# A change to a kernel

A Trainium2 kernel in Tile for eight cores. Each change is traced through the code before it is run; then its result is given, and at the end why.

## The inputs

From the reference program:

~~~python
kernel_name = 'mk_prb_d1_jaxref_r4_1d2902'
_drawn_inputs = setup_float32
def setup_float32(seed: int=0):
    np.random.seed(seed)
    _w = jnp.asarray
    def _L0_attn_setup():
        import jax, jax.numpy as jnp
        import numpy as np
        import math
        H = 512
        NH = 16
        HD = H // NH
        THETA = 10000.0
        def rotate_half(x):
            x1, x2 = (x[..., :HD // 2], x[..., HD // 2:])
            return jnp.concatenate((-x2, x1), axis=-1)
        def rope_tables(seq_len, dtype):
            inv_freq = 1.0 / THETA ** (np.arange(0, HD, 2, dtype=np.float32) / HD)
            t = np.arange(seq_len, dtype=np.float32)
            freqs = np.einsum('i,j->ij', t, inv_freq)
            emb = np.concatenate((freqs, freqs), axis=-1)
            return (jnp.asarray(np.cos(emb), dtype), jnp.asarray(np.sin(emb), dtype))
        key = jax.random.key(0)
        ks = jax.random.split(key, 5)
        B, S = (2, 512)
        scale = 1.0 / math.sqrt(H)
        return {'hidden_states': jax.random.normal(ks[0], (B, S, H), jnp.float32), 'Wq': jax.random.normal(ks[1], (H, H), jnp.float32) * scale, 'Wk': jax.random.normal(ks[2], (H, H), jnp.float32) * scale, 'Wv': jax.random.normal(ks[3], (H, H), jnp.float32) * scale, 'Wo': jax.random.normal(ks[4], (H, H), jnp.float32) * scale}
    _L0_attn_in = _L0_attn_setup()
    def _L0_ffn_setup():
        import jax, jax.numpy as jnp
        import numpy as np
        E = 64
        K = 4
        H = 512
        I = 384
        C = 64
        B, S = (1, 512)
        key = jax.random.key(0)
        ks = jax.random.split(key, 8)
        sh = 1.0 / np.sqrt(H).astype(np.float32)
        si = 1.0 / np.sqrt(I).astype(np.float32)
        return {'x': jax.random.normal(ks[0], (B, S, H), jnp.float32), 'w_router': jax.random.normal(ks[1], (E, H), jnp.float32) * sh, 'w_gate': jax.random.normal(ks[2], (E, H, I), jnp.float32) * sh, 'w_up': jax.random.normal(ks[3], (E, H, I), jnp.float32) * sh, 'w_down': jax.random.normal(ks[4], (E, I, H), jnp.float32) * si, 'w_sh_gate': jax.random.normal(ks[5], (H, I), jnp.float32) * sh, 'w_sh_up': jax.random.normal(ks[6], (H, I), jnp.float32) * sh, 'w_sh_down': jax.random.normal(ks[7], (I, H), jnp.float32) * si}
    _L0_ffn_in = _L0_ffn_setup()
    _d = {'L0_attn_hidden_states': _L0_attn_in['hidden_states'], 'L0_attn_Wq': _L0_attn_in['Wq'], 'L0_attn_Wk': _L0_attn_in['Wk'], 'L0_attn_Wv': _L0_attn_in['Wv'], 'L0_attn_Wo': _L0_attn_in['Wo'], 'L0_ffn_w_router': _L0_ffn_in['w_router'], 'L0_ffn_w_gate': _L0_ffn_in['w_gate'], 'L0_ffn_w_up': _L0_ffn_in['w_up'], 'L0_ffn_w_down': _L0_ffn_in['w_down'], 'L0_ffn_w_sh_gate': _L0_ffn_in['w_sh_gate'], 'L0_ffn_w_sh_up': _L0_ffn_in['w_sh_up'], 'L0_ffn_w_sh_down': _L0_ffn_in['w_sh_down']}
    _x0 = _d['L0_attn_hidden_states']
    _d['L0_attn_hidden_states'] = jax.random.normal(jax.random.fold_in(jax.random.key(0), 1), (8, 512, 512), dtype=_x0.dtype)
    del _x0
    return _d
def setup_float32(seed=0):
    import zlib
    import numpy as np
    out = dict(_drawn_inputs(seed))
    spreads = {}
    factors = {}
    for name, (base, spread) in spreads.items():
        noise = np.random.default_rng([zlib.crc32(name.encode()), seed]).standard_normal(out[name].shape)
        drawn = base * np.exp(spread * noise) if base else spread * noise
        out[name] = jnp.asarray(drawn.astype(out[name].dtype))
    for name, factor in factors.items():
        out[name] = (out[name] * factor).astype(out[name].dtype)
    return out
def setup_inputs():
    return {k: jnp.asarray(v).astype(jnp.bfloat16) for k, v in setup_float32(0).items()}
~~~

## The kernel

This version passes the check below.

~~~python
from contextlib import ExitStack
import numpy as np
import ml_dtypes
import concourse.bass as bass
from concourse import mybir
from concourse.libnrt import ArmIdentity, get_dma_mask_from_physical
BF = mybir.dt.bfloat16
F32 = mybir.dt.float32
I32 = mybir.dt.int32
AF = mybir.ActivationFunctionType
OP = mybir.AluOpType
AX = mybir.AxisListType
GROUPS = [list(range(8))]
CORES = ("core_a", "core_b", "hbm")
H, S, NH, HD, E, I, C = 512, 512, 16, 32, 64, 384, 64
EPS = 1e-5
SCALE = 1.0 / float(np.sqrt(HD))
BIG = 1e6
SAFE = 60.0
def input_shard_spec():
    return {
        "L0_attn_Wq": (CORES, None),
        "L0_attn_Wk": (CORES, None),
        "L0_attn_Wv": (CORES, None),
        "L0_attn_Wo": (CORES, None),
        "L0_ffn_w_gate": (CORES, None, None),
        "L0_ffn_w_up": (CORES, None, None),
        "L0_ffn_w_down": (CORES, None, None),
    }
def _tables():
    inv = 1.0 / 10000.0 ** (np.arange(0, HD, 2, dtype=np.float32) / HD)
    fr = np.einsum("i,j->ij", np.arange(S, dtype=np.float32), inv)
    emb = np.concatenate((fr, fr), axis=-1)
    cos, sin = np.cos(emb).T, np.sin(emb).T
    t = {}
    t["ident"] = np.eye(128)
    t["cos"] = np.tile(cos, (4, 1))
    t["sin"] = np.tile(sin, (4, 1))
    rot = np.zeros((128, 128))
    for g in range(4):
        for i in range(16):
            rot[g * 32 + i, g * 32 + 16 + i] = -1.0
            rot[g * 32 + 16 + i, g * 32 + i] = 1.0
    t["rotT"] = rot.T
    t["before"] = np.triu(np.ones((128, 128)), 1)
    t["ones"] = np.ones((128, 128))
    be = np.arange(64)
    pre = ((be[:, None] % 8) == (be[None, :] % 8)) & (be[:, None] // 8 < be[None, :] // 8)
    t["pre"] = np.concatenate([pre.astype(np.float32), np.zeros((64, 64))], axis=0)
    cm = np.full((64, 8, 64), BIG)
    for p in range(64):
        cm[p, p % 8] = np.arange(64)
    t["cmat"] = np.concatenate([cm.reshape(64, 512), np.zeros((64, 512))], axis=0)
    nrm = np.zeros((128, 108))
    for p in range(128):
        nrm[p, 44 + p // 32] = 1.0
    t["nrm"] = nrm
    off, cols, arrs = {}, 0, []
    for k, v in t.items():
        off[k] = (cols, v.shape[1])
        cols += v.shape[1]
        arrs.append(v)
    tab = np.concatenate(arrs, axis=1).astype(np.float32).astype(ml_dtypes.bfloat16)
    e = np.arange(64)
    slot = (e % 8 // 2) * 1024 + (e // 8) * 128 + (e % 2) * 64 + 1
    f = np.zeros((128, 67), np.float32)
    f[:, 0:64] = slot[None, :]
    f[:, 64] = np.arange(128) % 64
    f[:, 65] = np.arange(128) % 64 + 1
    f[:, 66] = np.arange(128) // 8 * 512
    return tab, off, f
def kernel(tc, ins, outs):
    nc = tc.nc
    out = outs[0]
    V, A, G, P, SY = nc.vector, nc.scalar, nc.gpsimd, nc.tensor, nc.sync
    x_all = ins["L0_attn_hidden_states"]
    tab, off, ftab = _tables()
    dtab = nc.inline_tensor(tab, name="ctab")
    dftab = nc.inline_tensor(ftab, name="cftab")
    pid = nc.sync.partition_id()
    with tc.sbuf_pool(name="one", bufs=1) as p1, tc.sbuf_pool(name="two", bufs=2) as p2, \
            tc.sbuf_pool(name="prob", bufs=2) as pp, \
            tc.psum_pool(name="mm", bufs=4) as mm, tc.psum_pool(name="sc", bufs=2) as scp, \
            tc.tile_pool(name="dram", bufs=1, space=bass.MemoryType.DRAM) as dp, \
            ExitStack() as stack:
        stack.enter_context(tc.manual_schedule(engines={mybir.EngineType.PE, mybir.EngineType.Activation,
                                                        mybir.EngineType.DVE, mybir.EngineType.Pool}))
        def bank(dt=F32):
            return mm.tile([128, 2048 // mybir.dt.size(dt)], dt, name="bank", tag="bank")
        bulk = []
        def load(dst, src):
            d = SY.dma_start(out=dst, in_=src)
            if len(bulk) >= 3:
                tc.add_manual_dep(d.ins, bulk[-3].ins.name,
                                  mybir.DependencyInfo(mybir.DependencyClass.Sync, mybir.DependencyReason.DATA), reason="pace")
            bulk.append(d)
        warm = p1.tile([128, 1], F32, name="warm")
        V.memset(warm[:], 0.0)
        A.activation(out=warm[:], in_=warm[:], func=AF.Exp)
        ct = p1.tile([128, tab.shape[1]], BF, name="ct")
        SY.dma_start(out=ct[:, 0:128], in_=dtab[:, 0:128])
        wsh = p1.tile([128, 2, H], BF, name="wsh")
        for i, n in enumerate("qk"):
            A.dma_start(out=wsh[64 * i:64 * i + 64, 0], in_=ins[f"L0_attn_W{n}"][:, :])
        x = p1.tile([128, 4, H], BF, name="x")
        SY.dma_start(out=x[:], in_=x_all[bass.ds(pid, 1), :, :].rearrange("b (i p) h -> p (b i) h", p=128))
        wr = p1.tile([64, H], BF, name="wr")
        A.dma_start(out=wr[:], in_=ins["L0_ffn_w_router"][:, :])
        for i, n in enumerate("vo"):
            A.dma_start(out=wsh[64 * i:64 * i + 64, 1], in_=ins[f"L0_attn_W{n}"][:, :])
        def const(name, rows=128):
            o, n = off[name]
            return ct[0:rows, o:o + n]
        ident = const("ident")
        load(ct[:, 128:], dtab[:, 128:])
        ft = p1.tile([128, ftab.shape[1]], F32, name="ft")
        load(ft[:], dftab[:, :])
        we = [p1.tile([128, 4608], BF, name=f"we{e}", tag=f"we{e}") for e in range(8)]
        wg = [t[:, 0:1536].rearrange("p (k i) -> p k i", k=4) for t in we]
        wu = [t[:, 1536:3072].rearrange("p (k i) -> p k i", k=4) for t in we]
        wd = [t[:, 3072:4608].rearrange("p (k i) -> p k i", k=3) for t in we]
        wsg = p1.tile([128, 4, I], BF, name="wsg")
        wsu = p1.tile([128, 4, I], BF, name="wsu")
        wsd = p1.tile([128, 3, H], BF, name="wsd")
        def load_expert(e):
            load(wg[e], ins["L0_ffn_w_gate"][e].rearrange("(k p) i -> p k i", p=128))
            load(wu[e], ins["L0_ffn_w_up"][e].rearrange("(k p) i -> p k i", p=128))
            load(wd[e], ins["L0_ffn_w_down"][e].rearrange("(k p) i -> p k i", p=128))
        load(wsg[:], ins["L0_ffn_w_sh_gate"].rearrange("(k p) i -> p k i", p=128))
        load(wsu[:], ins["L0_ffn_w_sh_up"].rearrange("(k p) i -> p k i", p=128))
        for e in range(8):
            load_expert(e)
        load(wsd[:], ins["L0_ffn_w_sh_down"].rearrange("(k p) i -> p k i", p=128))
        def inv_sqrt(dst, var, n, key):
            v = p1.tile([128, n], F32, name=f"isv{key}")
            h = p1.tile([128, n], F32, name=f"ish{key}")
            a = p1.tile([128, n], F32, name=f"isa{key}")
            y = p1.tile([128, n], F32, name=f"isy{key}")
            V.tensor_scalar(v[:], var, EPS, None, op0=OP.add)
            V.tensor_scalar(h[:], v[:], -0.5, None, op0=OP.mult)
            V.tensor_scalar(a[:].bitcast(I32), v[:].bitcast(I32), 1, None, op0=OP.logical_shift_right)
            V.tensor_scalar(y[:].bitcast(I32), a[:].bitcast(I32), -1.0, float(0x5F3759DF), op0=OP.mult, op1=OP.add)
            for it in range(2):
                V.tensor_mul(a[:], y[:], y[:])
                V.tensor_mul(a[:], a[:], h[:])
                V.scalar_tensor_tensor(dst if it == 1 else y[:], a[:], 1.5, y[:], op0=OP.add, op1=OP.mult)
        cap = p1.tile([64, S], BF, name="cap")
        G.memset(cap[:], 128.0)
        vv = p1.tile([128, 4, NH, HD + 1], BF, name="vv")
        G.memset(vv[:, :, :, HD:HD + 1], 1.0)
        lg = p1.tile([128, 4, E + 4], F32, name="lg")
        G.memset(lg[:, :, E:E + 4], -3e38)
        yall = dp.tile([4097, H], BF, name="yall")
        zero = p1.tile([1, H], BF, name="zero")
        G.memset(zero[:], 0.0)
        SY.dma_start(out=yall[0:1, :], in_=zero[:])
        wsT = p1.tile([128, 2, 4, 128], BF, name="wsT")
        wall = p1.tile([128, 2, 8, 512], BF, name="wall")
        rw = p1.tile([64, S], BF, name="rw")
        myoff = p1.tile([64, 1], BF, name="myoff")
        col = ExitStack()
        cc1 = col.enter_context(tc.collective(replica_groups=GROUPS, shared_outs=[wall[:, 0], wall[:, 1], rw[:], myoff[:], yall[1:4097, :]], sems=8))
        waits = {}
        def share_weights(a):
            b = bank(BF)
            for k in range(4):
                P.transpose(b[:, 128 * k:128 * k + 128], wsh[:, a, 128 * k:128 * k + 128], ident)
            A.copy(out=wsT[:, a], in_=b[:, 0:512].rearrange("p (k o) -> p k o", k=4))
            waits[a] = cc1.remote_dma_broadcast_einops(wall[:, a], wsT[:, a].rearrange("p k o -> p (k o)"),
                                                       remote_sem=cc1.sems[a], repeat="R p f -> S p R f")
        def wait_weights(a):
            cc1.wait_inc(cc1.sems[a], waits[a], acquire=[wall[:, a]])
        wallv = wall[:].rearrange("p a r (k w o) -> p a r k w o", k=4, w=2)
        def wT(n, k):
            return wallv[:, 1, :, k, "vo".index(n), :]
        st = p1.tile([128, 4, 6], F32, name="st")
        mv = p1.tile([128, 4, 2], F32, name="mv")
        rstd = p1.tile([128, 4], F32, name="rstd")
        nmean = p1.tile([128, 4], F32, name="nmean")
        xT = p1.tile([128, 4, S], BF, name="xT", tag="xT")
        wrT = p1.tile([128, 4, E], BF, name="wrT")
        lg_ps = bank()
        def x_transpose(i):
            b = bank(BF)
            for k in range(4):
                P.transpose(b[:, 128 * k:128 * k + 128], x[:, i, 128 * k:128 * k + 128], ident)
            A.copy(out=xT[:, :, 128 * i:128 * i + 128], in_=b[:, 0:512].rearrange("p (k t) -> p k t", k=4))
            V.bn_stats(st[:, i], x[:, i])
            V.bn_aggr(mv[:, i], st[:, i])
        def logits(i):
            for k in range(4):
                P.matmul(lg_ps[:, E * i:E * i + E], lhsT=xT[:, k, 128 * i:128 * i + 128], rhs=wrT[:, k],
                         start=(k == 0), stop=(k == 3))
        b = bank(BF)
        for k in range(4):
            P.transpose(b[:, 64 * k:64 * k + 64], wr[:, 128 * k:128 * k + 128], ct[0:64, 0:64])
        A.copy(out=wrT[:], in_=b[:, 0:256].rearrange("p (k e) -> p k e", k=4))
        share_weights(0)
        x_transpose(0)
        x_transpose(1)
        logits(0)
        share_weights(1)
        x_transpose(2)
        logits(1)
        x_transpose(3)
        logits(2)
        ws_ps = bank()
        for k in range(4):
            P.matmul(ws_ps[:, 0:E], lhsT=const("ones"), rhs=wrT[:, k], start=(k == 0), stop=(k == 3))
        wsum = p1.tile([128, E], F32, name="wsum")
        A.copy(out=wsum[:], in_=ws_ps[:, 0:E])
        logits(3)
        inv_sqrt(rstd[:], mv[:, :, 1], 4, "x")
        V.tensor_scalar(nmean[:], mv[:, :, 0], -1.0, None, op0=OP.mult)
        nmr = p1.tile([128, 4], F32, name="nmr")
        V.tensor_mul(nmr[:], nmean[:], rstd[:])
        xn = p1.tile([128, 4, H], BF, name="xn", tag="xn")
        xnT = p1.tile([128, 4, S], BF, name="xnT", tag="xnT")
        for i in range(4):
            if i < 2:
                V.tensor_scalar(xn[:, i], x[:, i], mv[:, i, 0:1], rstd[:, i:i + 1], op0=OP.subtract, op1=OP.mult)
            else:
                A.activation(out=xn[:, i], in_=x[:, i], func=AF.Identity, scale=rstd[:, i:i + 1], bias=nmr[:, i:i + 1])
        for i in (0, 2, 1, 3):
            b = bank(BF)
            for k in range(4):
                P.transpose(b[:, 128 * k:128 * k + 128], xn[:, i, 128 * k:128 * k + 128], ident)
            A.copy(out=xnT[:, :, 128 * i:128 * i + 128], in_=b[:, 0:512].rearrange("p (k t) -> p k t", k=4))
        mx = p1.tile([128, 4, 8], F32, name="mx")
        for i in range(4):
            V.scalar_tensor_tensor(lg[:, i, 0:E], wsum[:], nmean[:, i:i + 1], lg_ps[:, E * i:E * i + E], op0=OP.mult, op1=OP.add)
        for i in range(4):
            V.max(mx[:, i], lg[:, i, 0:E])
        nb = p1.tile([128, 4], F32, name="nb")
        V.scalar_tensor_tensor(nb[:], mx[:, :, 0], -1.0, rstd[:], op0=OP.mult, op1=OP.mult)
        ex = p1.tile([128, 4, E], F32, name="ex")
        for i in range(4):
            A.activation(out=ex[:, i], in_=lg[:, i, 0:E], func=AF.Exp, scale=rstd[:, i:i + 1], bias=nb[:, i:i + 1])
        V.memset(mx[:, :, 4:8], -3e38)
        mr = p1.tile([128, 4, E + 4], F32, name="mr", tag="mr")
        for i in range(4):
            V.match_replace(mr[:, i], in_to_replace=mx[:, i], in_values=lg[:, i], imm_value=3e38)
        M = p1.tile([128, 4, E], BF, name="M")
        V.tensor_scalar(M[:], mr[:, :, 0:E], 1e38, None, op0=OP.is_ge)
        V.tensor_mul(ex[:], ex[:], M[:])
        ssum = p1.tile([128, 4], F32, name="ssum")
        V.tensor_reduce(ssum[:], ex[:], axis=AX.X, op=OP.add)
        V.reciprocal(ssum[:], ssum[:])
        Wt = p1.tile([128, 4, E], BF, name="Wt")
        V.tensor_mul(ex[:], ex[:], ssum[:].unsqueeze(2).to_broadcast([128, 4, E]))
        V.scalar_tensor_tensor(Wt[:], ex[:], 1e-30, M[:], op0=OP.max, op1=OP.mult)
        wtT = p1.tile([64, S], BF, name="wtT")
        def send_choices():
            b = bank(BF)
            for i in range(4):
                P.transpose(b[0:64, 128 * i:128 * i + 128], Wt[:, i], ident)
            A.copy(out=wtT[:], in_=b[0:64, 0:512])
            inc = cc1.remote_dma_broadcast_einops(rw[:], wtT[:], remote_sem=cc1.sems[2], rearrange="R (S e) t -> S (R e) t")
            wait_weights(1)
            cc1.wait_inc(cc1.sems[2], inc, acquire=[rw[:]])
        wait_weights(0)
        qk = p1.tile([128, 4, 2, S], BF, name="qk", tag="qk")
        raws = {}
        flag = p1.tile([1, 1], I32, name="flag")
        scl = p1.tile([128, 1], F32, name="scl")
        norms = scp.tile([128, 2, 512], F32, name="norms", tag="sp")
        def qk_project(g, w):
            b = bank()
            for k in range(4):
                for c in range(2):
                    P.matmul(b[64 * c:64 * c + 64, :], lhsT=wallv[:, 0, 2 * g + c, k, w, :], rhs=xnT[:, k],
                             start=(k == 0), stop=(k == 3), tile_position=(0, 64 * c))
            raw = p2.tile([128, S], BF, name="raw")
            A.copy(out=raw[:], in_=b[:])
            sq = p2.tile([128, S], BF, name="sq")
            A.activation(out=sq[:], in_=b[:], func=AF.Square)
            t1 = p2.tile([128, S], BF, name="t1")
            G.tensor_mul(t1[:], raw[:], const("cos"))
            raws[g, w] = raw, t1, sq
        def qk_rotate(g, w):
            raw, t1, sq = raws.pop((g, w))
            b2 = bank()
            P.matmul(b2[:], lhsT=const("rotT"), rhs=raw[:], start=True, stop=True)
            o = 44 - 32 * w - 4 * g
            P.matmul(norms[0:64, 0, :], lhsT=const("nrm")[:, o:o + 64], rhs=sq[:], start=(g == 0 and w == 0), stop=(g == 3 and w == 1))
            t2 = p2.tile([128, S], BF, name="t2")
            V.tensor_mul(t2[:], b2[:], const("sin"))
            V.tensor_add(qk[:, g, w], t1[:], t2[:])
        def v_project(j):
            b = bank()
            for k in range(4):
                P.matmul(b[:], lhsT=xnT[:, k, 128 * j:128 * j + 128], rhs=wT("v", k), start=(k == 0), stop=(k == 3))
            A.copy(out=vv[:, j, :, 0:HD], in_=b[:].rearrange("p (h d) -> p h d", h=NH))
        rm = p1.tile([64, S], BF, name="rm")
        cum = p1.tile([64, S], BF, name="cum")
        offs = p1.tile([64, 2], F32, name="offs")
        oh1 = p1.tile([64, 512], BF, name="oh1")
        oh = p1.tile([64, 512], BF, name="oh")
        aux = p1.tile([64, 2], BF, name="aux")
        offb = p1.tile([64, 1], BF, name="offb")
        axs = p1.tile([128, 4, 2], F32, name="axs")
        xe = p1.tile([128, 4, H], BF, name="xe", tag="xe")
        xeT = p1.tile([128, 4, 512], BF, name="xeT")
        thr = p1.tile([128, 4, 2], F32, name="thr")
        tidx = p1.tile([128, 4], I32, name="tidx")
        cnt = p1.tile([128, 4], F32, name="cnt")
        wslot = p1.tile([128, 4], F32, name="wslot")
        est = p1.tile([128, 4, 6], F32, name="est")
        emv = p1.tile([128, 4, 2], F32, name="emv")
        erstd = p1.tile([128, 4], F32, name="erstd")
        enmr = p1.tile([128, 4], F32, name="enmr")
        cs = p1.tile([128, 4, S], BF, name="cs", tag="xT")
        def slots_a():
            V.tensor_scalar(rm[:], rw[:], 0.0, None, op0=OP.is_gt)
            V.tensor_tensor_scan(cum[:], rm[:], cap[:], 0.0, op0=OP.add, op1=OP.min)
        def slots_o():
            of_ps = bank()
            P.matmul(of_ps[0:64, 0:1], lhsT=const("pre", 64)[:, 0:64], rhs=cum[:, S - 1:S], start=True, stop=True)
            V.tensor_scalar(offs[:, 0:1], of_ps[0:64, 0:1], 128.0, None, op0=OP.min)
            V.tensor_add(offs[:, 1:2], offs[:, 0:1], cum[:, S - 1:S])
            V.tensor_scalar(oh1[:], const("cmat", 64), offs[:, 0:1], None, op0=OP.is_ge)
            V.scalar_tensor_tensor(oh[:], const("cmat", 64), offs[:, 1:2], oh1[:], op0=OP.is_lt, op1=OP.mult)
            V.tensor_copy(aux[:, 0:1], offs[:, 0:1])
            V.tensor_copy(aux[:, 1:2], ft[0:64, 66:67])
            V.tensor_copy(offb[:], offs[:, 0:1])
        def slots_x():
            ax_ps = bank()
            for s in range(4):
                P.matmul(ax_ps[:, 2 * s:2 * s + 2], lhsT=oh[:, 128 * s:128 * s + 128], rhs=aux[:], start=True, stop=True)
            V.tensor_copy(axs[:], ax_ps[:, 0:8].rearrange("p (s a) -> p s a", s=4))
            V.tensor_scalar(thr[:, :, 0], axs[:, :, 0], -1.0, ft[:, 64:65], op0=OP.mult, op1=OP.add)
            V.tensor_scalar(thr[:, :, 1], axs[:, :, 0], 1.0, ft[:, 64:65], op0=OP.mult, op1=OP.subtract)
        def slots_b(s):
            cps = bank()
            P.matmul(cps[:], lhsT=oh[:, 128 * s:128 * s + 128], rhs=cum[:], start=True, stop=True)
            junk = p2.tile([128, S], BF, name="junk")
            V.tensor_scalar(junk[:], cps[:], thr[:, s, 0:1], 0.0, op0=OP.is_le, op1=OP.add, accum_out=cnt[:, s:s + 1])
            A.activation(out=cs[:, s], in_=cps[:], func=AF.Identity, bias=thr[:, s, 1:2])
            V.tensor_add(tidx[:, s:s + 1], cnt[:, s:s + 1], axs[:, s, 1:2])
            G.indirect_dma_start(out=xe[:, s], out_offset=None, in_=x_all.rearrange("b s h -> (b s) h"),
                                 in_offset=bass.IndirectOffsetOnAxis(ap=tidx[:, s:s + 1], axis=0))
        def slots_w(s):
            wps = bank()
            P.matmul(wps[:], lhsT=oh[:, 128 * s:128 * s + 128], rhs=rw[:], start=True, stop=True)
            junk = p2.tile([128, S], BF, name="junk2")
            V.scalar_tensor_tensor(junk[:], cs[:, s], 1.0, wps[:], op0=OP.is_equal, op1=OP.mult,
                                   accum_out=wslot[:, s:s + 1])
        def send_offsets():
            inc = cc1.remote_dma_broadcast_einops(myoff[:], offb[:], remote_sem=cc1.sems[3], rearrange="R (S e) t -> S (R e) t")
            cc1.wait_inc(cc1.sems[3], inc, acquire=[myoff[:]])
        def slots_n():
            for s in range(4):
                V.bn_stats(est[:, s], xe[:, s])
                V.bn_aggr(emv[:, s], est[:, s])
            inv_sqrt(erstd[:], emv[:, :, 1], 4, "e")
            V.scalar_tensor_tensor(enmr[:], emv[:, :, 0], -1.0, erstd[:], op0=OP.mult, op1=OP.mult)
        def slots_e():
            for s in range(4):
                if s % 2:
                    V.tensor_scalar(xe[:, s], xe[:, s], emv[:, s, 0:1], erstd[:, s:s + 1], op0=OP.subtract, op1=OP.mult)
                else:
                    A.activation(out=xe[:, s], in_=xe[:, s], func=AF.Identity, scale=erstd[:, s:s + 1], bias=enmr[:, s:s + 1])
        def slots_t(s):
            b = bank(BF)
            for k in range(4):
                P.transpose(b[:, 128 * k:128 * k + 128], xe[:, s, 128 * k:128 * k + 128], ident)
            dst, srcv = xeT[:, :, 128 * s:128 * s + 128], b[:, 0:512].rearrange("p (k c) -> p k c", k=4)
            if s % 2:
                V.tensor_copy(dst, srcv)
            else:
                A.copy(out=dst, in_=srcv)
        ao = p1.tile([128, 4, H], BF, name="ao")
        rl = p1.tile([128, 8, 4, 2], F32, name="rl")
        probs = {}
        def scores(hp, part):
            r0 = 64 * (hp % 2)
            sp = scp.tile([128, 2, 512], F32, name="sp")
            o = 0
            diag = []
            for j in ((0,), (1,), (2, 3))[part]:
                n = S - 128 * j
                for hh in range(2):
                    r = r0 + 32 * hh
                    P.matmul(sp[:, hh, o:o + n], lhsT=qk[r:r + 32, hp // 2, 1, 128 * j:128 * j + 128],
                             rhs=qk[r:r + 32, hp // 2, 0, 128 * j:], start=True, stop=True, tile_position=(r, 0))
                diag.append(o)
                o += n
            pr = pp.tile([128, 2, o], BF, name=f"pr{part}", tag=f"pr{part}", bufs=2)
            A.activation(out=pr[:], in_=sp[:, :, 0:o], func=AF.Exp, scale=scl[:, 0:1])
            for d in diag:
                G.affine_select(out=pr[:, :, d:d + 128], in_=pr[:, :, d:d + 128], pattern=[[0, 2], [1, 128]], compare_op=OP.is_ge,
                                fill=0.0, base=0, channel_multiplier=-1)
            probs[hp, part] = pr
        def weigh(hp):
            pv = bank()
            pv4 = pv[:, 0:4 * 2 * 33].rearrange("p (i h d) -> p i h d", i=4, h=2)
            pr = [probs.pop((hp, part)) for part in range(3)]
            where = [(pr[0], 0), (pr[1], 0), (pr[2], 0), (pr[2], 256)]
            for i in range(4):
                for hh in range(2):
                    for j in range(i + 1):
                        t, o = where[j]
                        o += 128 * (i - j)
                        P.matmul(pv4[:, i, hh, :], lhsT=t[:, hh, o:o + 128],
                                 rhs=vv[:, j, 2 * hp + hh, :], start=(j == 0), stop=(j == i))
            V.reciprocal(rl[:, hp], pv4[:, :, :, HD])
            V.tensor_mul(ao[:, :, 64 * hp:64 * hp + 64].rearrange("p i (h d) -> p i h d", h=2), pv4[:, :, :, 0:HD],
                         rl[:, hp].unsqueeze(3).to_broadcast([128, 4, 2, HD]))
        def check_norms():
            top = p1.tile([64, 4], F32, name="top")
            okb = p1.tile([16, 128], BF, name="okb")
            V.tensor_reduce(top[:, 0:1], norms[0:64, 0, :], axis=AX.X, op=OP.max)
            V.tensor_copy(top[0:16, 1:2], top[32:48, 0:1])
            V.tensor_mul(top[0:16, 2:3], top[0:16, 0:1], top[0:16, 1:2])
            V.tensor_scalar(top[0:16, 3:4], top[0:16, 2:3], (SAFE / SCALE) ** 2, None, op0=OP.is_le)
            V.tensor_copy(okb[:], top[0:16, 3:4].to_broadcast([16, 128]))
            b = bank()
            P.matmul(b[:, 0:1], lhsT=okb[:], rhs=const("ones")[0:16, 0:1], start=True, stop=True)
            V.tensor_scalar(scl[:], b[:, 0:1], 15.5, SCALE, op0=OP.is_ge, op1=OP.mult)
            V.tensor_copy(flag[:], b[0:1, 0:1])
        def attend_safely():
            ok = nc.values_load(flag[0:1, 0:1],
                                min_val=0, max_val=16)
            with tc.If(ok != 16):
                with tc.For_i(0, NH // 4, 1) as it:
                  for hh in range(4):
                    r, hp = 32 * hh, bass.ds(it, 1)
                    qc = p1.tile([32, 512], F32, name="fqc", tag="tgs")[:].bitcast(BF).rearrange("p (w t) -> p w t", w=2)
                    V.tensor_copy(qc.unsqueeze(1), qk[r:r + 32, hp, :, :])
                    vh = p2.tile([128, 512], BF, name="fvh", tag="t2")[:, 0:132].rearrange("p (j d) -> p j d", j=4)
                    V.tensor_copy(vh.unsqueeze(2), vv[:, :, bass.ds(4 * it + hh, 1), :])
                    for i in range(4):
                        n = 128 * i + 128
                        ps = bank()
                        P.matmul(ps[:, 0:n], lhsT=qc[:, 0, 128 * i:128 * i + 128], rhs=qc[:, 1, 0:n],
                                 start=True, stop=True)
                        sc = p1.tile([128, S], F32, name="fsc", tag="ths")
                        if i:
                            V.tensor_copy(sc[:, 0:n - 128], ps[:, 0:n - 128])
                        V.scalar_tensor_tensor(sc[:, n - 128:n], const("before"), -1e30, ps[:, n - 128:n], op0=OP.mult, op1=OP.add)
                        top = p1.tile([128, 2], F32, name="ftop")
                        V.tensor_reduce(top[:, 0:1], sc[:, 0:n], axis=AX.X, op=OP.max)
                        V.tensor_scalar(top[:, 1:2], top[:, 0:1], -SCALE, None, op0=OP.mult)
                        pb = p2.tile([128, S], BF, name="fpb", tag="raw")
                        A.activation(out=pb[:, 0:n], in_=sc[:, 0:n], func=AF.Exp, scale=SCALE, bias=top[:, 1:2])
                        bt = bank(BF)
                        for j in range(i + 1):
                            P.transpose(bt[:, 128 * j:128 * j + 128], pb[:, 128 * j:128 * j + 128], ident)
                        pT = p2.tile([128, S], BF, name="fpT", tag="t1")
                        A.copy(out=pT[:, 0:n], in_=bt[:, 0:n])
                        pv = bank()
                        for j in range(i + 1):
                            P.matmul(pv[:, 0:HD + 1], lhsT=pT[:, 128 * j:128 * j + 128], rhs=vh[:, j, :],
                                     start=(j == 0), stop=(j == i))
                        rr = p1.tile([128, 1], F32, name="frr")
                        V.reciprocal(rr[:], pv[:, HD:HD + 1])
                        V.tensor_scalar(ao[:, i, bass.ds(128 * it + 32 * hh, 32)], pv[:, 0:HD], rr[:], None, op0=OP.mult)
        def glu(dst, gp, up, n, pool, key):
            th = pool.tile([128, n], F32, name=f"th{key}")
            A.activation(out=th[:], in_=gp, func=AF.Tanh, scale=0.5)
            t = pool.tile([128, n], F32, name=f"tg{key}")
            V.scalar_tensor_tensor(t[:], th[:], 1.0, gp, op0=OP.add, op1=OP.mult)
            V.scalar_tensor_tensor(dst, t[:], 0.5, up, op0=OP.mult, op1=OP.mult)
        hs = {}
        def expert_in(e):
            gu = bank()
            for w, base in ((wg[e], 0), (wu[e], 192)):
                for mi in range(3):
                    for k in range(4):
                        P.matmul(gu[:, base + 64 * mi:base + 64 * mi + 64], lhsT=w[:, k, 128 * mi:128 * mi + 128],
                                 rhs=xeT[:, k, 64 * e:64 * e + 64], start=(k == 0), stop=(k == 3))
            hT = p2.tile([128, 192], BF, name=f"hT{e % 2}")
            glu(hT[:], gu[:, 0:192], gu[:, 192:384], 192, p2, "e")
            hs[e] = hT
        def expert_out(s):
            yp = bank()
            for mi in range(3):
                for e2 in range(2):
                    P.matmul(yp[64 * e2:64 * e2 + 64, :], lhsT=hs[2 * s + e2][:, 64 * mi:64 * mi + 64], rhs=wd[2 * s + e2][:, mi],
                             start=(mi == 0), stop=(mi == 2), tile_position=(0, 64 * e2))
            ys = p2.tile([128, H], BF, name="ys")
            V.tensor_scalar(ys[:], yp[:], wslot[:, s:s + 1], None, op0=OP.mult)
            y = yall[1 + 1024 * s:1025 + 1024 * s, :].rearrange("(r p) h -> r p h", r=8)
            ybc[s] = cc1.remote_dma_broadcast_einops(y, ys[:], remote_sem=cc1.sems[4 + s], repeat="R p f -> S R p f")
        ybc = {}
        def wait_experts():
            for s in range(4):
                cc1.wait_inc(cc1.sems[4 + s], ybc[s], acquire=[yall[1 + 1024 * s:1025 + 1024 * s, :]])
            col.close()
        hsT = p1.tile([128, 3, S], BF, name="hsT")
        def shared(mi):
            bg, bu = bank(), bank()
            for w, bb in ((wsg, bg), (wsu, bu)):
                for k in range(4):
                    P.matmul(bb[:], lhsT=w[:, k, 128 * mi:128 * mi + 128], rhs=xnT[:, k], start=(k == 0), stop=(k == 3))
            glu(hsT[:, mi], bg[:], bu[:], S, p1, "s")
        sidx = p1.tile([128, 4, 4], I32, name="sidx")
        def places():
            offrow = p1.tile([64, 128], BF, name="offrow")
            V.tensor_copy(offrow[:], myoff[:].to_broadcast([64, 128]))
            pos = bank()
            for i in range(4):
                o = pos[:, 64 * i:64 * i + 64]
                P.matmul(o, lhsT=offrow[:], rhs=ct[0:64, 0:64], start=True, stop=False)
                for i2 in range(i):
                    P.matmul(o, lhsT=const("ones"), rhs=M[:, i2], start=False, stop=False)
                P.matmul(o, lhsT=const("before"), rhs=M[:, i], start=False, stop=True)
            sl = p1.tile([128, 4, E], F32, name="sl")
            ok = p1.tile([128, 4, E], F32, name="ok", tag="mr")
            posv = pos[:, 0:256].rearrange("p (i e) -> p i e", i=4)
            V.scalar_tensor_tensor(ok[:], posv, float(C), M[:], op0=OP.is_lt, op1=OP.mult)
            V.tensor_add(sl[:], posv, ft[:, 0:64].unsqueeze(1).to_broadcast([128, 4, E]))
            V.tensor_mul(sl[:], sl[:], ok[:])
            s8 = p1.tile([128, 4, 8], F32, name="s8")
            for i in range(4):
                V.max(s8[:, i], sl[:, i])
            V.tensor_copy(sidx[:], s8[:, :, 0:4])
        qp, qr, vp = qk_project, qk_rotate, v_project
        order = [(qp, 0, 0), (qp, 0, 1), (qr, 0, 0), (send_choices,), (qp, 1, 0), (qr, 0, 1), (qp, 1, 1), (qr, 1, 0),
                 (slots_a,), (qp, 2, 0), (vp, 0), (slots_o,), (qr, 1, 1), (qp, 2, 1), (slots_x,), (vp, 1),
                 (slots_b, 0), (slots_b, 1), (qr, 2, 0), (slots_b, 2), (slots_b, 3), (qp, 3, 0), (qr, 2, 1), (qp, 3, 1), (qr, 3, 0),
                 (vp, 2), (qr, 3, 1), (vp, 3), (check_norms,), (send_offsets,),
                 (scores, 0, 0), (scores, 0, 1), (slots_n,), (shared, 0), (scores, 0, 2), (scores, 1, 0), (scores, 1, 1), (weigh, 0),
                 (slots_e,), (shared, 1), (scores, 1, 2), (slots_t, 0), (slots_t, 1), (slots_t, 2), (slots_t, 3),
                 (expert_in, 0), (scores, 2, 0), (expert_in, 1), (scores, 2, 1), (weigh, 1), (slots_w, 0), (slots_w, 1),
                 (scores, 2, 2), (expert_out, 0),
                 (expert_in, 2), (scores, 3, 0), (expert_in, 3), (scores, 3, 1), (weigh, 2), (slots_w, 2), (slots_w, 3),
                 (scores, 3, 2), (expert_out, 1),
                 (expert_in, 4), (scores, 4, 0), (expert_in, 5), (scores, 4, 1), (weigh, 3), (scores, 4, 2), (expert_out, 2),
                 (expert_in, 6), (scores, 5, 0), (expert_in, 7), (scores, 5, 1), (weigh, 4), (scores, 5, 2), (expert_out, 3),
                 (scores, 6, 0), (scores, 6, 1), (weigh, 5), (shared, 2), (scores, 6, 2),
                 (scores, 7, 0), (scores, 7, 1), (weigh, 6), (places,), (scores, 7, 2), (wait_experts,), (weigh, 7),
                 (attend_safely,)]
        for step in order:
            step[0](*step[1:])
        home = {a.logical: a.pa for a in (ArmIdentity(k, n=128) for k in range(128))}
        late = p1.tile([128, 8, H], BF, name="late", tag="qk")
        res, aoT = late[:, 0:4], late[:, 4:8]
        ev = [p1.tile([128, 8, H], BF, name=f"ev{i}", tag=f"we{i}") for i in range(4)]
        gt = [p1.tile([128, 4, H], BF, name=f"gt{i}", tag=("xe", "xT", "xn", "xnT")[i]) for i in range(4)]
        outp = []
        def gather(i):
            for k in range(4):
                G.indirect_dma_start(out=gt[i][:, k], out_offset=None, in_=yall[:, :],
                                     in_offset=bass.IndirectOffsetOnAxis(ap=sidx[:, i, k:k + 1], axis=0))
        def project_out(i):
            b = bank()
            for k in range(4):
                P.matmul(b[:], lhsT=aoT[:, k, 128 * i:128 * i + 128], rhs=wT("o", k), start=(k == 0), stop=False)
            for k in range(3):
                P.matmul(b[:], lhsT=hsT[:, k, 128 * i:128 * i + 128], rhs=wsd[:, k], start=False, stop=False)
            outp.append(b)
        def combine(i):
            for k in range(4):
                P.matmul(outp[i][:], lhsT=ident, rhs=gt[i][:, k], start=False, stop=(k == 3))
            V.tensor_add(res[:, i], outp[i][:], x[:, i])
        def assemble(cc, i):
            for arm in tc.SwitchCoreId([mybir.EngineType.Pool, mybir.EngineType.SP], n=128):
                r = arm.logical % 8
                chip = [home[arm.logical - r + c] for c in range(8)]
                if r:
                    cc.remote_dma(ev[i][:, r], res[:, i], remote_sem=cc.sems[i], pid=chip[0].pnc, routing_id=chip[0].rid,
                                  dma_engine_mask=get_dma_mask_from_physical(chip[r].phys, chip[0].phys))
                else:
                    if i == 0:
                        cc.wait_entry_barrier(synchronizes=[])
                    inc = sum(bin(get_dma_mask_from_physical(c.phys, chip[0].phys)).count("1") for c in chip[1:])
                    cc.wait_inc(cc.sems[i], inc, acquire=[ev[i][:]])
                    SY.dma_start(out=out[0:1, 128 * i:128 * i + 128, :].rearrange("b p h -> (b p) h"), in_=res[:, i])
                    SY.dma_start(out=out[1:8, 128 * i:128 * i + 128, :].rearrange("b p h -> p b h"), in_=ev[i][:, 1:8])
        for i in range(4):
            b = bank(BF)
            for k in range(4):
                P.transpose(b[:, 128 * k:128 * k + 128], ao[:, i, 128 * k:128 * k + 128], ident)
            A.copy(out=aoT[:, :, 128 * i:128 * i + 128], in_=b[:, 0:512].rearrange("p (k t) -> p k t", k=4))
        for i in range(4):
            project_out(i)
        for i in range(4):
            gather(i)
        with tc.collective(replica_groups=GROUPS, shared_outs=[t[:] for t in ev], sems=4) as cc:
            for i in range(4):
                combine(i)
                assemble(cc, i)
~~~

## The check

Each version is built for the chip and then run in the instruction-level simulator with its race detector on. The run must end, and the outputs must be finite and agree with the reference within bounds. A version can fail by a data race, a semaphore race, a deadlock, NaN or inf, wrong values, a read of memory that it has not written, or a refusal by the build. The simulator fills memory that was never written with NaN and refuses most reads of bytes that still belong to an earlier tile. Tile gives a tile its slot at its first write; tiles of one tag take their slots in the order in which the code first writes them, while other ready work may be reordered; a deadlock over slots is found when the kernel is built.

## Change 1, to the kernel above

~~~diff
--- before.py
+++ after.py
@@ -83,8 +83,7 @@
             tc.psum_pool(name="mm", bufs=4) as mm, tc.psum_pool(name="sc", bufs=2) as scp, \
             tc.tile_pool(name="dram", bufs=1, space=bass.MemoryType.DRAM) as dp, \
             ExitStack() as stack:
-        stack.enter_context(tc.manual_schedule(engines={mybir.EngineType.PE, mybir.EngineType.Activation,
-                                                        mybir.EngineType.DVE, mybir.EngineType.Pool}))
+        stack.enter_context(tc.manual_schedule(engines={mybir.EngineType.PE, mybir.EngineType.Pool}))
         def bank(dt=F32):
             return mm.tile([128, 2048 // mybir.dt.size(dt)], dt, name="bank", tag="bank")
         bulk = []
@@ -137,12 +136,17 @@
             a = p1.tile([128, n], F32, name=f"isa{key}")
             y = p1.tile([128, n], F32, name=f"isy{key}")
             V.tensor_scalar(v[:], var, EPS, None, op0=OP.add)
+            yield
             V.tensor_scalar(h[:], v[:], -0.5, None, op0=OP.mult)
             V.tensor_scalar(a[:].bitcast(I32), v[:].bitcast(I32), 1, None, op0=OP.logical_shift_right)
+            yield
             V.tensor_scalar(y[:].bitcast(I32), a[:].bitcast(I32), -1.0, float(0x5F3759DF), op0=OP.mult, op1=OP.add)
             for it in range(2):
+                yield
                 V.tensor_mul(a[:], y[:], y[:])
+                yield
                 V.tensor_mul(a[:], a[:], h[:])
+                yield
                 V.scalar_tensor_tensor(dst if it == 1 else y[:], a[:], 1.5, y[:], op0=OP.add, op1=OP.mult)
         cap = p1.tile([64, S], BF, name="cap")
         G.memset(cap[:], 128.0)
@@ -210,7 +214,8 @@
         wsum = p1.tile([128, E], F32, name="wsum")
         A.copy(out=wsum[:], in_=ws_ps[:, 0:E])
         logits(3)
-        inv_sqrt(rstd[:], mv[:, :, 1], 4, "x")
+        for _ in inv_sqrt(rstd[:], mv[:, :, 1], 4, "x"):
+            pass
         V.tensor_scalar(nmean[:], mv[:, :, 0], -1.0, None, op0=OP.mult)
         nmr = p1.tile([128, 4], F32, name="nmr")
         V.tensor_mul(nmr[:], nmean[:], rstd[:])
@@ -350,10 +355,18 @@
             cc1.wait_inc(cc1.sems[3], inc, acquire=[myoff[:]])
         def slots_n():
             for s in range(4):
+                yield
                 V.bn_stats(est[:, s], xe[:, s])
+                yield
                 V.bn_aggr(emv[:, s], est[:, s])
-            inv_sqrt(erstd[:], emv[:, :, 1], 4, "e")
+        def slots_r():
+            yield from inv_sqrt(erstd[:], emv[:, :, 1], 4, "e")
+            yield
             V.scalar_tensor_tensor(enmr[:], emv[:, :, 0], -1.0, erstd[:], op0=OP.mult, op1=OP.mult)
+        def in_turn(*steps):
+            left = [f() for f in steps]
+            while left:
+                left = [g for g in left if next(g, "end") != "end"]
         def slots_e():
             for s in range(4):
                 if s % 2:
@@ -372,6 +385,8 @@
         ao = p1.tile([128, 4, H], BF, name="ao")
         rl = p1.tile([128, 8, 4, 2], F32, name="rl")
         probs = {}
+        mask = p1.tile([128, 128], BF, name="mask")
+        V.tensor_add(mask[:], const("before"), ident)
         def scores(hp, part):
             r0 = 64 * (hp % 2)
             sp = scp.tile([128, 2, 512], F32, name="sp")
@@ -387,6 +402,10 @@
                 o += n
             pr = pp.tile([128, 2, o], BF, name=f"pr{part}", tag=f"pr{part}", bufs=2)
             A.activation(out=pr[:], in_=sp[:, :, 0:o], func=AF.Exp, scale=scl[:, 0:1])
+            if hp > 4:
+                d = pr[:, :, 0:128 * (o // 128)].rearrange("p h (c t) -> p h c t", t=128)[:, :, 0:diag[-1] // 128 + 1:2]
+                V.tensor_mul(d, d, mask[:].unsqueeze(1).unsqueeze(1).to_broadcast([128, 2, len(diag), 128]))
+                diag = []
             for d in diag:
                 G.affine_select(out=pr[:, :, d:d + 128], in_=pr[:, :, d:d + 128], pattern=[[0, 2], [1, 128]], compare_op=OP.is_ge,
                                 fill=0.0, base=0, channel_multiplier=-1)
@@ -410,12 +429,18 @@
             top = p1.tile([64, 4], F32, name="top")
             okb = p1.tile([16, 128], BF, name="okb")
             V.tensor_reduce(top[:, 0:1], norms[0:64, 0, :], axis=AX.X, op=OP.max)
+            yield
             V.tensor_copy(top[0:16, 1:2], top[32:48, 0:1])
+            yield
             V.tensor_mul(top[0:16, 2:3], top[0:16, 0:1], top[0:16, 1:2])
+            yield
             V.tensor_scalar(top[0:16, 3:4], top[0:16, 2:3], (SAFE / SCALE) ** 2, None, op0=OP.is_le)
+            yield
             V.tensor_copy(okb[:], top[0:16, 3:4].to_broadcast([16, 128]))
             b = bank()
             P.matmul(b[:, 0:1], lhsT=okb[:], rhs=const("ones")[0:16, 0:1], start=True, stop=True)
+            yield
+            yield
             V.tensor_scalar(scl[:], b[:, 0:1], 15.5, SCALE, op0=OP.is_ge, op1=OP.mult)
             V.tensor_copy(flag[:], b[0:1, 0:1])
         def attend_safely():
@@ -431,7 +456,8 @@
                     V.tensor_copy(vh.unsqueeze(2), vv[:, :, bass.ds(4 * it + hh, 1), :])
                     for i in range(4):
                         n = 128 * i + 128
-                        ps = bank()
+                        ps2 = scp.tile([128, 2, 512], F32, name="fps", tag="sp")
+                        ps = ps2[:, 0]
                         P.matmul(ps[:, 0:n], lhsT=qc[:, 0, 128 * i:128 * i + 128], rhs=qc[:, 1, 0:n],
                                  start=True, stop=True)
                         sc = p1.tile([128, S], F32, name="fsc", tag="ths")
@@ -443,12 +469,12 @@
                         V.tensor_scalar(top[:, 1:2], top[:, 0:1], -SCALE, None, op0=OP.mult)
                         pb = p2.tile([128, S], BF, name="fpb", tag="raw")
                         A.activation(out=pb[:, 0:n], in_=sc[:, 0:n], func=AF.Exp, scale=SCALE, bias=top[:, 1:2])
-                        bt = bank(BF)
+                        bt = scp.tile([128, 2, 1024], BF, name="fbt", tag="sp")[:, 0]
                         for j in range(i + 1):
                             P.transpose(bt[:, 128 * j:128 * j + 128], pb[:, 128 * j:128 * j + 128], ident)
                         pT = p2.tile([128, S], BF, name="fpT", tag="t1")
                         A.copy(out=pT[:, 0:n], in_=bt[:, 0:n])
-                        pv = bank()
+                        pv = ps2[:, 1]
                         for j in range(i + 1):
                             P.matmul(pv[:, 0:HD + 1], lhsT=pT[:, 128 * j:128 * j + 128], rhs=vh[:, j, :],
                                      start=(j == 0), stop=(j == i))
@@ -488,12 +514,17 @@
                 cc1.wait_inc(cc1.sems[4 + s], ybc[s], acquire=[yall[1 + 1024 * s:1025 + 1024 * s, :]])
             col.close()
         hsT = p1.tile([128, 3, S], BF, name="hsT")
-        def shared(mi):
-            bg, bu = bank(), bank()
-            for w, bb in ((wsg, bg), (wsu, bu)):
+        sh = []
+        def shared(mi, part=None):
+            if part != 2:
+                w = wsu if part == 1 else wsg
+                sh.append(bank())
                 for k in range(4):
-                    P.matmul(bb[:], lhsT=w[:, k, 128 * mi:128 * mi + 128], rhs=xnT[:, k], start=(k == 0), stop=(k == 3))
-            glu(hsT[:, mi], bg[:], bu[:], S, p1, "s")
+                    P.matmul(sh[-1][:], lhsT=w[:, k, 128 * mi:128 * mi + 128], rhs=xnT[:, k], start=(k == 0), stop=(k == 3))
+            if part is None:
+                shared(mi, 1)
+            if part in (None, 2):
+                glu(hsT[:, mi], sh[-2][:], sh[-1][:], S, p1, "s")
         sidx = p1.tile([128, 4, 4], I32, name="sidx")
         def places():
             offrow = p1.tile([64, 128], BF, name="offrow")
@@ -515,46 +546,45 @@
             for i in range(4):
                 V.max(s8[:, i], sl[:, i])
             V.tensor_copy(sidx[:], s8[:, :, 0:4])
-        qp, qr, vp = qk_project, qk_rotate, v_project
-        order = [(qp, 0, 0), (qp, 0, 1), (qr, 0, 0), (send_choices,), (qp, 1, 0), (qr, 0, 1), (qp, 1, 1), (qr, 1, 0),
-                 (slots_a,), (qp, 2, 0), (vp, 0), (slots_o,), (qr, 1, 1), (qp, 2, 1), (slots_x,), (vp, 1),
-                 (slots_b, 0), (slots_b, 1), (qr, 2, 0), (slots_b, 2), (slots_b, 3), (qp, 3, 0), (qr, 2, 1), (qp, 3, 1), (qr, 3, 0),
-                 (vp, 2), (qr, 3, 1), (vp, 3), (check_norms,), (send_offsets,),
-                 (scores, 0, 0), (scores, 0, 1), (slots_n,), (shared, 0), (scores, 0, 2), (scores, 1, 0), (scores, 1, 1), (weigh, 0),
-                 (slots_e,), (shared, 1), (scores, 1, 2), (slots_t, 0), (slots_t, 1), (slots_t, 2), (slots_t, 3),
-                 (expert_in, 0), (scores, 2, 0), (expert_in, 1), (scores, 2, 1), (weigh, 1), (slots_w, 0), (slots_w, 1),
-                 (scores, 2, 2), (expert_out, 0),
-                 (expert_in, 2), (scores, 3, 0), (expert_in, 3), (scores, 3, 1), (weigh, 2), (slots_w, 2), (slots_w, 3),
-                 (scores, 3, 2), (expert_out, 1),
-                 (expert_in, 4), (scores, 4, 0), (expert_in, 5), (scores, 4, 1), (weigh, 3), (scores, 4, 2), (expert_out, 2),
-                 (expert_in, 6), (scores, 5, 0), (expert_in, 7), (scores, 5, 1), (weigh, 4), (scores, 5, 2), (expert_out, 3),
-                 (scores, 6, 0), (scores, 6, 1), (weigh, 5), (shared, 2), (scores, 6, 2),
-                 (scores, 7, 0), (scores, 7, 1), (weigh, 6), (places,), (scores, 7, 2), (wait_experts,), (weigh, 7),
-                 (attend_safely,)]
-        for step in order:
-            step[0](*step[1:])
         home = {a.logical: a.pa for a in (ArmIdentity(k, n=128) for k in range(128))}
-        late = p1.tile([128, 8, H], BF, name="late", tag="qk")
-        res, aoT = late[:, 0:4], late[:, 4:8]
         ev = [p1.tile([128, 8, H], BF, name=f"ev{i}", tag=f"we{i}") for i in range(4)]
         gt = [p1.tile([128, 4, H], BF, name=f"gt{i}", tag=("xe", "xT", "xn", "xnT")[i]) for i in range(4)]
         outp = []
+        kept = {}
         def gather(i):
             for k in range(4):
                 G.indirect_dma_start(out=gt[i][:, k], out_offset=None, in_=yall[:, :],
                                      in_offset=bass.IndirectOffsetOnAxis(ap=sidx[:, i, k:k + 1], axis=0))
-        def project_out(i):
+        def shared_out(i):
             b = bank()
-            for k in range(4):
-                P.matmul(b[:], lhsT=aoT[:, k, 128 * i:128 * i + 128], rhs=wT("o", k), start=(k == 0), stop=False)
             for k in range(3):
-                P.matmul(b[:], lhsT=hsT[:, k, 128 * i:128 * i + 128], rhs=wsd[:, k], start=False, stop=False)
+                P.matmul(b[:], lhsT=hsT[:, k, 128 * i:128 * i + 128], rhs=wsd[:, k], start=(k == 0), stop=False)
             outp.append(b)
         def combine(i):
             for k in range(4):
-                P.matmul(outp[i][:], lhsT=ident, rhs=gt[i][:, k], start=False, stop=(k == 3))
+                P.matmul(outp[i][:], lhsT=ident, rhs=gt[i][:, k], start=False, stop=False)
+        def turn_attention():
+            late = p1.tile([128, 8, H], BF, name="late", tag="qk")
+            res, aoT = late[:, 0:4], late[:, 4:8]
+            kept.update(res=res, aoT=aoT)
+            for a in range(2):
+                b = scp.tile([128, 2, 1024], BF, name="aop", tag="sp")
+                for c in range(2):
+                    i = 2 * a + c
+                    for k in range(4):
+                        P.transpose(b[:, c, 128 * k:128 * k + 128], ao[:, i, 128 * k:128 * k + 128], ident)
+                    dst, srcv = aoT[:, :, 128 * i:128 * i + 128], b[:, c, 0:512].rearrange("p (k t) -> p k t", k=4)
+                    if c:
+                        V.tensor_copy(dst, srcv)
+                    else:
+                        A.copy(out=dst, in_=srcv)
+        def project_out(i):
+            res, aoT = kept["res"], kept["aoT"]
+            for k in range(4):
+                P.matmul(outp[i][:], lhsT=aoT[:, k, 128 * i:128 * i + 128], rhs=wT("o", k), start=False, stop=(k == 3))
             V.tensor_add(res[:, i], outp[i][:], x[:, i])
         def assemble(cc, i):
+            res = kept["res"]
             for arm in tc.SwitchCoreId([mybir.EngineType.Pool, mybir.EngineType.SP], n=128):
                 r = arm.logical % 8
                 chip = [home[arm.logical - r + c] for c in range(8)]
@@ -568,16 +598,31 @@
                     cc.wait_inc(cc.sems[i], inc, acquire=[ev[i][:]])
                     SY.dma_start(out=out[0:1, 128 * i:128 * i + 128, :].rearrange("b p h -> (b p) h"), in_=res[:, i])
                     SY.dma_start(out=out[1:8, 128 * i:128 * i + 128, :].rearrange("b p h -> p b h"), in_=ev[i][:, 1:8])
-        for i in range(4):
-            b = bank(BF)
-            for k in range(4):
-                P.transpose(b[:, 128 * k:128 * k + 128], ao[:, i, 128 * k:128 * k + 128], ident)
-            A.copy(out=aoT[:, :, 128 * i:128 * i + 128], in_=b[:, 0:512].rearrange("p (k t) -> p k t", k=4))
-        for i in range(4):
-            project_out(i)
-        for i in range(4):
-            gather(i)
+        qp, qr, vp = qk_project, qk_rotate, v_project
+        order = [(qp, 0, 0), (qp, 0, 1), (qr, 0, 0), (send_choices,), (qp, 1, 0), (qr, 0, 1), (qp, 1, 1), (qr, 1, 0),
+                 (slots_a,), (qp, 2, 0), (vp, 0), (slots_o,), (qr, 1, 1), (qp, 2, 1), (slots_x,), (vp, 1),
+                 (slots_b, 0), (slots_b, 1), (qr, 2, 0), (slots_b, 2), (slots_b, 3), (qp, 3, 0), (qr, 2, 1), (qp, 3, 1), (qr, 3, 0),
+                 (vp, 2), (qr, 3, 1), (vp, 3), (shared, 0, 0), (in_turn, check_norms, slots_n), (shared, 0, 1),
+                 (send_offsets,), (scores, 0, 0), (scores, 0, 1), (in_turn, slots_r), (slots_e,), (shared, 0, 2), (scores, 0, 2),
+                 (slots_t, 0), (slots_t, 1), (slots_t, 2), (slots_t, 3),
+                 (scores, 1, 0), (scores, 1, 1), (expert_in, 0), (weigh, 0), (expert_in, 1), (scores, 1, 2), (slots_w, 0), (slots_w, 1),
+                 (expert_in, 2), (scores, 2, 0), (expert_out, 0), (expert_in, 3), (scores, 2, 1), (weigh, 1), (slots_w, 2), (slots_w, 3),
+                 (scores, 2, 2), (expert_in, 4), (scores, 3, 0), (expert_out, 1), (expert_in, 5), (scores, 3, 1), (weigh, 2),
+                 (scores, 3, 2), (expert_in, 6), (scores, 4, 0), (expert_out, 2), (expert_in, 7), (scores, 4, 1), (weigh, 3),
+                 (scores, 4, 2), (places,), (expert_out, 3),
+                 (scores, 5, 0), (scores, 5, 1), (weigh, 4), (shared, 1), (scores, 5, 2), (wait_experts,), (gather, 0), (gather, 1),
+                 (scores, 6, 0), (scores, 6, 1), (weigh, 5), (shared, 2), (scores, 6, 2), (shared_out, 0), (gather, 2),
+                 (scores, 7, 0), (scores, 7, 1), (weigh, 6), (shared_out, 1), (scores, 7, 2), (shared_out, 2), (weigh, 7), (combine, 0),
+                 (attend_safely,), (turn_attention,), (project_out, 0), (shared_out, 3), (combine, 1), (project_out, 1)]
+        for step in order:
+            step[0](*step[1:])
         with tc.collective(replica_groups=GROUPS, shared_outs=[t[:] for t in ev], sems=4) as cc:
-            for i in range(4):
-                combine(i)
-                assemble(cc, i)
+            assemble(cc, 0)
+            gather(3)
+            assemble(cc, 1)
+            combine(2)
+            project_out(2)
+            assemble(cc, 2)
+            combine(3)
+            project_out(3)
+            assemble(cc, 3)
~~~

### Trace

1. Hunks in the diff's order.
- `manual_schedule` loses Activation and DVE; PE and Pool stay in written order.
- `inv_sqrt`, `slots_n`, `slots_r`, `check_norms` become generators driven by `in_turn` or a `for`.
- New SBUF tile `mask` [128,128] BF; `scores` with `hp > 4` masks on DVE.
- `attend_safely` takes `ps`, `bt`, `pv` from tag `sp` (two PSUM banks per tile, 2 slots) rather than tag `bank` (4 slots).
- `shared` splits into parts through list `sh`.
- `project_out` splits into `shared_out` and `project_out`; `late` (tag `qk`) is made in `turn_attention`; `ev` and `gt` are made before `order` runs.
- New `order`; gathers 0 to 2 move into `order`, gather 3 goes inside the second collective.

2. Generators. `left = [g for g in left if next(g, "end") != "end"]`: a bare `yield` gives None, so the generator stays; exhaustion gives "end" and drops it. `check_norms`, `slots_n` and `slots_r` are reached only through `in_turn`; `inv_sqrt(..., "x")` is drained by `for _ in`. None is called bare, so no body is skipped. `slots_r` writes `erstd` and `enmr` through `yield from`, and `(slots_e,)` follows it in `order`. `slots_n` writes `emv` before both.

3. Order inside `check_norms`: the interleaving puts `bn_stats` and `bn_aggr` between its steps, but its own chain keeps its order. `P.matmul(b[:, 0:1], lhsT=okb[:]...)` is written after `V.tensor_copy(okb[:]...)`, and `scl` and `flag` are written before the first `scores`. Tile records these as dependencies, so freeing DVE and ACT from written order cannot move a reader ahead of its writer.

4. Mask. Does `before + ident` equal the removed select? `before` is `triu(ones, 1)`: 1 for t > p. Adding `ident` gives 1 for t >= p. The select keeps t - p >= 0. Partitions of `pr` are keys (`lhsT=qk[..., 1, ...]`) and columns are queries, so the same triangle is kept.
Slices: part 0 has o=512, diag=[0], slice `0:1:2`, one block. Part 1 has o=384, diag=[0], one block. Part 2 has diag=[0,256], o=384, slice `0:3:2`, blocks 0 and 2, matching `len(diag)`=2. The mask view is [128,2,len,128] with zero steps; three free dims, both SBUF inputs starting at partition 0. Inputs and output of the in-place product coincide exactly. In the Trainium skill's VectorE page `tensor_tensor` has no two-port mode, so the split-stream overlap hazard does not arise.

5. Could inf times 0 reach `pr`? When the norm bound fails, `scl` is 0 and Exp gives 1; when it holds, the exponent is bounded by 60. `mask` is written from `ct` after both loads of `ct`, before `order` starts. No NaN comes from here.

6. `shared`. `(shared, 0, 0)`: `part != 2`, `w = wsg`, sh=[gate]. `(shared, 0, 1)`: `wsu`, sh=[gate, up]. `(shared, 0, 2)`: only `glu(hsT[:, 0], sh[-2], sh[-1])`. No other `shared` lies between. `(shared, 1)`: part None takes `wsg`, recursion with 1 takes `wsu`, then glu. Gate and up are in the right places.

7. Bank count, tag `bank`, 4 slots. Around shared 0: gate, the `check_norms` bank, up: 3 live at most, and the glu is written before `slots_t`. At the end: `shared_out(0)` 1; `weigh(6)` 2, then released; `shared_out(1)`, `shared_out(2)` make 3 held; `weigh(7)` makes 4. Then `project_out(0)` ends with `V.tensor_add(res[:, 0]...)`, and `shared_out(3)` needs a slot: `weigh(7)`'s is free after its `tensor_mul`. A strict ring would give `weigh(7)` the slot of `outp[0]`. Does the pool rotate? Slots come from a free pool. The opening also shows it: with `lg_ps` the fifth bank written, `ws_ps` the ninth and `logits(3)` after it, a ring would already be stuck. No cycle.

8. Tag `sp`, 2 slots. `norms` holds one until `V.tensor_reduce(top...)`, written before `scores(0, 0)`. In the fallback, `ps2` holds one and `bt` the other; the next `ps2` can use `bt`'s after `A.copy(out=pT...)`. `pv = ps2[:, 1]` is the second bank of the same tile, 512 F32 = 2 KiB, so its start flag does not clear the bits of `ps`. `aop` [128,2,1024] BF is 4 KiB, the same size. ACT reads c=0 and DVE c=1 in separate banks, so no collision.

9. Other tags. `pr0`: hp and hp+1 live; `scores(2, 0)` follows `weigh(0)`, `scores(5, 0)` follows `weigh(3)`, `scores(7, 0)` follows `weigh(5)`. `hT0`: e0 and e2 live, `expert_out(0)` frees e0 before e4; `expert_out(1)` frees e2 before e6. `hT1`: e3 is freed by `expert_out(1)` before e7. `wslot` 0 and 1 are written before `expert_out(0)`, 2 and 3 before `expert_out(1)`.

10. Reused input slots. `gt[0]` takes `xe`, last read in `slots_t`; `gt[1]` takes `xT`, where `cs` is last read by `slots_w(3)`; `gt[2]` takes `xn`; `gt[3]` takes `xnT`, last read by `(shared, 2)`, before gather 3. The early `tile()` calls do not claim slots; first writes do. `late` first writes after `attend_safely`, the last reader of `qk`. `ev` is claimed only by the collective, after `expert_in` and `expert_out`.

11. Accumulation. `shared_out` starts with `start=(k == 0)`, `combine` uses start False, `project_out` ends with `stop=(k == 3)`. Each `outp` has a whole bank. By the Trainium skill's PSUM page a clear reaches only its own bank, so matmuls in the fallback's `sp` banks leave the open sums intact. Each sum has 3 + 4 + 4 terms, as before.

12. Pool waits. `wait_experts` follows all four `expert_out`, whose sends precede it on every core. `scores` from hp 5 no longer need Pool, so PE is not held there by it; `combine(0)` waits for gather 0, which follows `places` and the waits. Every core sends before it waits. In the second collective, `assemble(cc, 0)` may hold core 0 until others send `res[:, 0]`; those cores have project_out(0) already issued and need nothing from core 0's gather 3. `combine(3)` follows gather 3. The semaphores used remain one per index: `cc.sems[i]`, first waited at i=0 with the entry barrier as before. How the collective treats an indirect DMA between its sends is not printed.

13. Space: `mask` adds 256 bytes per partition. The large tiles come to roughly 201,000 bytes; small ones add a few thousand against about 208 KiB. It fits by more than 5 KiB.

14. Weighing. Nothing found fails. The riskiest new access is `weigh(7)` taking the fourth bank beside three open sums, closed by the free-pool allocation and by `sp` serving the fallback. Lesser risks are gather 3 inside the collective and the freed ACT and DVE order. The forecast is a pass.

Verdict before the run: it passes the check (chance of passing: 77 in 100).

### Result

The version passed the check.

## Why change 1 passed

A near version deadlocked:

~~~text
concourse.bass_interp.DeadlockException: Deadlock detected!
Tile bank_1519 (needed by I-1502, BassTileConditionalBlock from kernel.py::450) is waiting for a slot of tag 'bank' (without tag= or offset=, a tile's tag is its name) of pool 'mm' (bufs=4); only 3 of that tag's slots are held (by bank_1394, bank_1445, bank_1457), but this control-flow block can't start until as many are free as its body uses.
If the tiles on a line above must be live at the same time, raise bufs= for their tag or give some of them another tag.
Core 0, ins I-1881, InstMatmult from kernel.py::575 deadlocked waiting for instruction I-1627, InstTensorScalarPtr from kernel.py::483 to complete in instruction I-1881
[cut]
~~~

From that version to this one:

~~~diff
--- before.py
+++ after.py
@@ -84,6 +84,5 @@
             tc.tile_pool(name="dram", bufs=1, space=bass.MemoryType.DRAM) as dp, \
             ExitStack() as stack:
-        stack.enter_context(tc.manual_schedule(engines={mybir.EngineType.PE, mybir.EngineType.Activation,
-                                                        mybir.EngineType.DVE, mybir.EngineType.Pool}))
+        stack.enter_context(tc.manual_schedule(engines={mybir.EngineType.PE, mybir.EngineType.Pool}))
         def bank(dt=F32):
             return mm.tile([128, 2048 // mybir.dt.size(dt)], dt, name="bank", tag="bank")
@@ -458,5 +457,6 @@
                     for i in range(4):
                         n = 128 * i + 128
-                        ps = bank()
+                        ps2 = scp.tile([128, 2, 512], F32, name="fps", tag="sp")
+                        ps = ps2[:, 0]
                         P.matmul(ps[:, 0:n], lhsT=qc[:, 0, 128 * i:128 * i + 128], rhs=qc[:, 1, 0:n],
                                  start=True, stop=True)
@@ -470,10 +470,10 @@
                         pb = p2.tile([128, S], BF, name="fpb", tag="raw")
                         A.activation(out=pb[:, 0:n], in_=sc[:, 0:n], func=AF.Exp, scale=SCALE, bias=top[:, 1:2])
-                        bt = bank(BF)
+                        bt = scp.tile([128, 2, 1024], BF, name="fbt", tag="sp")[:, 0]
                         for j in range(i + 1):
                             P.transpose(bt[:, 128 * j:128 * j + 128], pb[:, 128 * j:128 * j + 128], ident)
                         pT = p2.tile([128, S], BF, name="fpT", tag="t1")
                         A.copy(out=pT[:, 0:n], in_=bt[:, 0:n])
-                        pv = bank()
+                        pv = ps2[:, 1]
                         for j in range(i + 1):
                             P.matmul(pv[:, 0:HD + 1], lhsT=pT[:, 128 * j:128 * j + 128], rhs=vh[:, j, :],
~~~

The place most likely to break is the fallback. `order` puts `(shared_out, 0)`, `(shared_out, 1)` and `(shared_out, 2)` before `(attend_safely,)`, so three of the four `bank` slots hold open sums when the conditional block starts.

The deciding rule comes from the message: a control-flow block "can't start until as many are free as its body uses". The near version's body drew `ps = bank()`, `bt = bank(BF)` and `pv = bank()`. Only bank_1394, bank_1445 and bank_1457 were held. The one free slot was therefore too few, so the body needed at least two. The holders end at the `V.tensor_add(res[:, i], ...)` of `project_out`, whose matmuls need `aoT`, hence `ao`, which the block writes. That closes the cycle. I-1627 is likely the fallback's write of `ao` and I-1881 likely a PE reader behind it.

Here `ps2 = scp.tile([128, 2, 512], F32, name="fps", tag="sp")`, `bt = scp.tile(...)` and `pv = ps2[:, 1]` draw on `sp` instead. Both its slots come free once the last `scores` tiles have been read by Exp; `aop` is written later. The block then needs no `bank` slot.

The trace in hindsight. The forecast was right. Step 8 has the fallback draw on `sp` and counts two `sp` tiles live at once, which fits its 2 slots.

The rule that a whole block reserves its slots was never tested. Step 7 walks past `(attend_safely,)`, and step 14 ranks `weigh(7)` first, although its slot is free again before the block.

Step 12 is false at "may hold core 0 until others send": `cc.wait_inc` executes nothing and holds no engine by default. This core's later reads and writes of `ev[i]`, here the output DMA, wait for the count.

Recounted and sound: the fifth and ninth bank in step 7, 4 KiB in step 8, 11 terms in step 11, about 201,000 bytes in step 13.

The pass settles the doubt about gather 3 inside the collective for the checker only; a chip run is not run.

To carry over. When tiles are held open across a Tile control-flow block, count the slots its whole body uses per tag against those still free, and check whether the holders' release depends on the block's output.
